# A change to a kernel

A Trainium2 kernel in raw Bass. Each change is traced through the code before it is run; then its result is given, and at the end why.

## The inputs

The reference program's inputs, by name, type and shape:

~~~text
dense_ctx: float32 [1024, 16]
ids: int32 [1024, 32]
tbl_0: float32 [1250, 64]
tbl_1: float32 [12500, 64]
tbl_2: float32 [12500, 64]
tbl_3: float32 [125000, 64]
tbl_4: float32 [125000, 64]
tbl_5: float32 [12500, 64]
tbl_6: float32 [125000, 64]
tbl_7: float32 [1250, 64]
tbl_8: float32 [1000, 64]
tbl_9: float32 [12500, 64]
tbl_10: float32 [1000, 64]
tbl_11: float32 [12500, 64]
tbl_12: float32 [1250, 64]
tbl_13: float32 [1000, 64]
tbl_14: float32 [12500, 64]
tbl_15: float32 [1250, 64]
tbl_16: float32 [1000, 64]
tbl_17: float32 [12500, 64]
tbl_18: float32 [1000, 64]
tbl_19: float32 [1250, 64]
tbl_20: float32 [1250, 64]
tbl_21: float32 [1000, 64]
tbl_22: float32 [1000, 64]
tbl_23: float32 [12500, 64]
tbl_24: float32 [1000, 64]
tbl_25: float32 [1250, 64]
tbl_26: float32 [1250, 64]
tbl_27: float32 [1250, 64]
tbl_28: float32 [1000, 64]
tbl_29: float32 [1000, 64]
tbl_30: float32 [1000, 64]
tbl_31: float32 [1000, 64]
W_top1: float32 [208, 512]
b_top1: float32 [512]
W_top2: float32 [512, 256]
b_top2: float32 [256]
W_top3: float32 [256, 1]
L0_rec_W1: float32 [128, 1024]
L0_rec_b1: float32 [128]
L0_rec_W2: float32 [128, 2048]
L0_rec_b2: float32 [128]
~~~

## The kernel

This version passes the check below.

~~~python
import concourse.bass as bass
from concourse import mybir
from contextlib import ExitStack
B = 1024
F = 32
D = 64
O = 128
H = 64
DENSE = 16
HID1, HID2 = 512, 256
P = 128
CB = 8
N = CB * D
CHUNKS = B // CB
PAIRS = CHUNKS // 2
BT = B // P
GS = P // F
PAIR_GATHERS = 2 * CB // GS
WRAP = F + F // 2
ROW = B * D
SH = P // F
K1 = (F // 2) // SH
HALF = F // 2
GH, GM = 16, 8
NI, NJ = H // GH, F // GM
PLAIN, SPLIT = (0, 2), (1, 3)
SPLIT_J = (NJ, NJ - 1)
REM = 2 * HALF
def build_dlrm(nc, a):
    fp32 = mybir.dt.float32
    fp32r = mybir.dt.float32r
    i32 = mybir.dt.int32
    ALU = mybir.AluOpType
    ACT = mybir.ActivationFunctionType
    ctx = ExitStack()
    with ctx:
        def sb(name, shape, dt=fp32):
            return ctx.enter_context(nc.sbuf_tensor(name, shape, dt))
        def ps(name, shape):
            return ctx.enter_context(nc.psum_tensor(name, shape, fp32))
        def sem(name):
            return ctx.enter_context(nc.semaphore(name))
        emb = nc.dram_tensor("emb_rows", [WRAP, ROW], fp32, kind="Internal")
        ids_n = sb("ids_n", [PAIRS, GS, PAIR_GATHERS, F], i32)
        ids_f = sb("ids_f", [PAIRS, PAIR_GATHERS, F * GS])
        table_row = sb("table_row", [P, 1])
        idx_all = sb("idx_all", [P, PAIR_GATHERS, PAIRS], i32)
        idx = sb("idx", [P, PAIR_GATHERS], i32)
        gathered = sb("gathered", [P, PAIR_GATHERS, D])
        w1T = sb("w1T", [P, K1, O])
        w1remT = [sb(f"w1remT_{s}", [3 * REM, O], fp32r) for s in range(2)]
        w2T = sb("w2T", [P, len(PLAIN) * NJ, O])
        w2full = sb("w2full", [P, O])
        w2hi = sb("w2hi", [P, len(SPLIT) * NJ, O], fp32r)
        w2lo = sb("w2lo", [P, len(SPLIT) * NJ, O], fp32r)
        w16hi = sb("w16hi", [P, HALF], fp32r)
        bias1 = sb("bias1", [P, 1])
        bias2 = sb("bias2", [P, 1])
        ident = sb("ident", [P, P])
        h0 = [sb(f"h0_{s}", [P, N]) for s in range(2)]
        h0shift = [sb(f"h0shift_{s}", [P, K1, N]) for s in range(2)]
        rem_a = sb("rem_a", [REM, N])
        rem_b = sb("rem_b", [REM, N])
        rem_prod = sb("rem_prod", [REM, N])
        rem_parts = sb("rem_parts", [3 * REM, N], fp32r)
        prod1 = [sb(f"prod1_{s}", [P, K1, N]) for s in range(2)]
        x1 = [sb(f"x1_{s}", [P, N]) for s in range(2)]
        x1rep = [sb(f"x1rep_{s}", [P, NI, N]) for s in range(2)]
        h0rep = [sb(f"h0rep_{s}", [P, NJ, N]) for s in range(2)]
        prod2 = [sb(f"prod2_{n}", [P, NJ, N]) for n in range(len(PLAIN))]
        prod2s = [sb(f"prod2s_{n}", [P, NJ, N]) for n in range(len(SPLIT))]
        prod2hi = [sb(f"prod2hi_{n}", [P, NJ, N], fp32r) for n in range(len(SPLIT))]
        prod2lo = [sb(f"prod2lo_{n}", [P, NJ, N], fp32r) for n in range(len(SPLIT))]
        z1 = sb("z1", [P, B])
        z2 = sb("z2", [P, B])
        dense_n = sb("dense_n", [P, BT, DENSE])
        denseT = sb("denseT", [DENSE, B])
        wt1a = sb("wt1a", [P, HID1])
        wt1b = sb("wt1b", [P, HID1])
        wt1c = sb("wt1c", [DENSE, HID1])
        wt2 = sb("wt2", [P, HID1 // P, HID2])
        wt3 = sb("wt3", [P, HID2 // P])
        bt1 = sb("bt1", [P, HID1 // P])
        bt2 = sb("bt2", [P, HID2 // P])
        hid1 = sb("hid1", [P, HID1 // P, N])
        hid2 = sb("hid2", [P, HID2 // P, N])
        y = sb("y", [1, B])
        acc1 = [ps(f"acc1_{s}", [P, N]) for s in range(2)]
        acc2 = [ps(f"acc2_{s}", [P, N]) for s in range(2)]
        tp = [ps(f"tp_{s}", [P, N]) for s in range(2)]
        weights_in = sem("weights_in")
        ids_in = sem("ids_in")
        ids_float = sem("ids_float")
        ids_turned = sem("ids_turned")
        idx_all_ready = sem("idx_all_ready")
        idx_ready = sem("idx_ready")
        lookups_begun = sem("lookups_begun")
        rows_gathered = sem("rows_gathered")
        emb_stored = sem("emb_stored")
        ident_zero = sem("ident_zero")
        ident_ready = sem("ident_ready")
        weights_grouped = sem("weights_grouped")
        weight_step = sem("weight_step")
        tp_filled = sem("tp_filled")
        tp_copied = sem("tp_copied")
        h0_in = [sem(f"h0_in_{s}") for s in range(2)]
        h0rep_in = [sem(f"h0rep_in_{s}") for s in range(2)]
        x1rep_in = [sem(f"x1rep_in_{s}") for s in range(2)]
        rem_in = sem("rem_in")
        rem_prod_ready = sem("rem_prod_ready")
        rem_hi_ready = sem("rem_hi_ready")
        prod1_ready = sem("prod1_ready")
        plain_ready = sem("plain_ready")
        split_ready = sem("split_ready")
        hi_ready = sem("hi_ready")
        lo_ready = sem("lo_ready")
        plain_used = sem("plain_used")
        split_used = sem("split_used")
        acc1_ready = sem("acc1_ready")
        x1_ready = sem("x1_ready")
        z2_ready = sem("z2_ready")
        hid1_mm = sem("hid1_mm")
        hid1_ready = sem("hid1_ready")
        hid2_mm = sem("hid2_mm")
        hid2_ready = sem("hid2_ready")
        y_mm = sem("y_mm")
        y_ready = sem("y_ready")
        y_stored = sem("y_stored")
        WEIGHT_DMAS = 12
        STORES = 16 * 2
        w1n = x1rep[0][:, 0:2, :].rearrange("o a n -> o (a n)")
        w2n = x1rep[1][:, :, :].rearrange("o a n -> o (a n)")
        w1fold = x1rep[0][:, 2, :]
        w16 = x1rep[0][:, 3, 0:HALF]
        w1rem = [x1rep[0][:, 3, P * (s + 1):P * (s + 1) + 3 * REM] for s in range(2)]
        w2r = prod2[0][:, :, :].rearrange("o i (j hm) -> o i j hm", j=NJ)
        transposes = [(w1fold[:, k * P:(k + 1) * P], P, w1T[:, k, :], None) for k in range(K1)]
        transposes += [(w1rem[s], 3 * REM, w1remT[s][:, :], None) for s in range(2)]
        for n, i in enumerate(PLAIN):
            transposes += [(w2r[:, i, j, :], P, w2T[:, NJ * n + j, :], None) for j in range(NJ)]
        for n, i in enumerate(SPLIT):
            transposes += [(w2r[:, i, j, :], P, w2hi[:, NJ * n + j, :], w2lo[:, NJ * n + j, :])
                           for j in range(SPLIT_J[n])]
        transposes += [(w2r[:, SPLIT[-1], NJ - 1, :], P, w2full[:, :], None)]
        transposes += [(dense_n[:, t, :], DENSE, denseT[:, t * P:(t + 1) * P], None) for t in range(BT)]
        def software_pipeline(eng, step):
            step(0, 0, 0, True, False)
            step(1, 0, 1, True, False)
            with eng.Fori(1, PAIRS - 1) as pair:
                step(2 * pair, pair, 0, False, False)
                step(2 * pair + 1, pair, 1, False, False)
            step(CHUNKS - 2, PAIRS - 1, 0, False, True)
            step(CHUNKS - 1, PAIRS - 1, 1, False, True)
        block = ctx.enter_context(nc.Block())
        @block.gpsimd
        def _(pool):
            nc.gpsimd.memset(ident[:, :], 0.0).then_inc(ident_zero, 1)
            pool.wait_ge(ident_zero, 1)
            nc.gpsimd.affine_select(out=ident[:, :], in_=ident[:, :], compare_op=ALU.not_equal, fill=1.0,
                                    base=0, pattern=[[-1, P]], channel_multiplier=1).then_inc(ident_ready, 1)
            pool.wait_ge(idx_all_ready, 1)
            with pool.Fori(0, PAIRS) as pair:
                nc.gpsimd.tensor_copy(idx[:, :].unsqueeze(2), idx_all[:, :, bass.ds(pair, 1)]).then_inc(idx_ready, 1)
                pool.wait_ge(idx_ready, pair + 1)
                pool.sem_inc(lookups_begun, 1)
                for g in range(PAIR_GATHERS):
                    nc.gpsimd.indirect_dma_start(
                        out=gathered[:, g, :], out_offset=None, in_=a["tables"],
                        in_offset=bass.IndirectOffsetOnAxis(ap=idx[:, g:g + 1], axis=0)).then_inc(rows_gathered, 16)
                pool.wait_ge(rows_gathered, 16 * PAIR_GATHERS * pair + 16 * PAIR_GATHERS)
                at = pair * (2 * N)
                for f0, nf in ((0, F), (F, WRAP - F)):
                    dst = bass.AP(emb, f0 * ROW + at, [[ROW, nf], [PAIR_GATHERS * D, GS], [1, PAIR_GATHERS * D]])
                    pool.dma_start(dst, gathered[0:nf * GS, :, :]).then_inc(emb_stored, 16)
                pool.wait_ge(emb_stored, STORES * pair + STORES)
        @block.sync
        def _(sp):
            sp.dma_start(ids_n[:, :, :, :], a["ids"].rearrange("(r q g) f -> r q g f", q=GS, g=PAIR_GATHERS)
                         ).then_inc(ids_in, 16)
            sp.dma_start(table_row[:, :], a["table_rows"]).then_inc(ids_in, 16)
            sp.dma_start(w1n, a["L0_rec_W1"]).then_inc(weights_in, 16)
            sp.dma_start(w2n, a["L0_rec_W2"]).then_inc(weights_in, 16)
            sp.dma_start(bias1[:, :], a["L0_rec_b1"].rearrange("(p one) -> p one", one=1)).then_inc(weights_in, 16)
            sp.dma_start(bias2[:, :], a["L0_rec_b2"].rearrange("(p one) -> p one", one=1)).then_inc(weights_in, 16)
            sp.dma_start(dense_n[:, :, :], a["dense_ctx"].rearrange("(t p) c -> p t c", p=P)).then_inc(weights_in, 16)
            sp.dma_start(wt1a[H:P, :], a["W_top1"][0:O - H, :]).then_inc(weights_in, 16)
            sp.dma_start(wt1b[:, :], a["W_top1"][O - H:2 * O - H, :]).then_inc(weights_in, 16)
            sp.dma_start(wt1c[:, :], a["W_top1"][2 * O - H:2 * O - H + DENSE, :]).then_inc(weights_in, 16)
            sp.dma_start(wt2[:, :, :], a["W_top2"].rearrange("(k p) n -> p k n", p=P)).then_inc(weights_in, 16)
            with nc.allow_non_contiguous_dma(reason="short columns of biases"):
                sp.dma_start(wt3[:, :], a["W_top3"].rearrange("(k p) one -> p (k one)", p=P)).then_inc(weights_in, 16)
                sp.dma_start(bt1[:, :], a["b_top1"].rearrange("(k p) -> p k", p=P)).then_inc(weights_in, 16)
                sp.dma_start(bt2[:, :], a["b_top2"].rearrange("(k p) -> p k", p=P)).then_inc(weights_in, 16)
            def load_h0(col, s):
                sp.dma_start(h0[s][:, :], bass.AP(emb, col, [[0, SH], [ROW, F], [1, N]])).then_inc(h0_in[s], 16)
                for k in range(K1):
                    src = bass.AP(emb, SH * k * ROW + col, [[ROW, SH], [ROW, F], [1, N]])
                    sp.dma_start(h0shift[s][:, k, :], src).then_inc(h0_in[s], 16)
            def load_rem(col):
                for t, f0 in ((rem_a, 0), (rem_b, HALF)):
                    src = bass.AP(emb, f0 * ROW + col, [[N, 2], [ROW, HALF], [1, N]])
                    sp.dma_start(t[:, :], src).then_inc(rem_in, 16)
            def load_h0rep(col, s):
                for j in range(NJ):
                    src = bass.AP(emb, GM * j * ROW + col, [[0, GH], [ROW, GM], [1, N]])
                    sp.dma_start(h0rep[s][:, j, :], src).then_inc(h0rep_in[s], 16)
            def replicate_x1(s):
                for i in range(NI):
                    src = x1[s][GH * i:GH * (i + 1), :].unsqueeze(1).to_broadcast([GH, GM, N])
                    sp.dma_start(x1rep[s][:, i, :], src).then_inc(x1rep_in[s], 16)
            sp.wait_ge(emb_stored, STORES)
            load_rem(0)
            load_h0(0, 0)
            load_h0(N, 1)
            load_h0rep(0, 0)
            load_h0rep(N, 1)
            sp.wait_ge(x1_ready, 1)
            replicate_x1(0)
            def step(c, pair, s, first, last):
                if not last and s == 0:
                    sp.wait_ge(emb_stored, STORES * pair + 2 * STORES)
                if first and s == 0:
                    sp.wait_ge(prod1_ready, 1)
                else:
                    sp.wait_ge(plain_ready, len(PLAIN) * c)
                if not last:
                    load_h0((c + 2) * N, s)
                    if s == 0:
                        load_rem((c + 2) * N)
                if not (last and s == 1):
                    sp.wait_ge(x1_ready, c + 2)
                    replicate_x1(1 - s)
                if not last:
                    sp.wait_ge(plain_ready, len(PLAIN) * c + len(PLAIN))
                    load_h0rep((c + 2) * N, s)
            software_pipeline(sp, step)
            sp.wait_ge(y_ready, 2)
            sp.dma_start(a["out"].rearrange("b one -> one b"), y[:, :]).then_inc(y_stored, 16)
            sp.wait_ge(y_stored, 16)
        @block.vector
        def _(dve):
            dve.wait_ge(ids_in, 32)
            nc.vector.tensor_copy(ids_f[:, :, :].rearrange("r g (f q) -> r g f q", q=GS),
                                  ids_n[:, :, :, :].rearrange("r q g f -> r g f q")).then_inc(ids_float, 1)
            dve.wait_ge(ids_turned, 1)
            nc.vector.tensor_scalar(idx_all[:, :, :], tp[0][:, 0:PAIR_GATHERS * PAIRS].rearrange(
                "p (g r) -> p g r", g=PAIR_GATHERS), table_row[:, :], None, ALU.add).then_inc(idx_all_ready, 1)
            dve.wait_ge(weights_in, 16 * WEIGHT_DMAS)
            for s in range(K1 * SH):
                for i0, n in ((0, F - s), (F - s, s)):
                    if n == 0:
                        continue
                    m0 = (i0 + s) % F
                    ij, ji = i0 * F + m0, m0 * F + i0
                    dst = w1fold[:, s * F + i0:s * F + i0 + n]
                    x = w1n[:, ij:ij + (n - 1) * (F + 1) + 1:F + 1]
                    if s == 0:
                        nc.vector.tensor_copy(dst, x)
                    else:
                        nc.vector.tensor_tensor(dst, x, w1n[:, ji:ji + (n - 1) * (F + 1) + 1:F + 1], ALU.add)
            ij, ji = HALF, HALF * F
            nc.vector.tensor_tensor(w16, w1n[:, ij:ij + (HALF - 1) * (F + 1) + 1:F + 1],
                                    w1n[:, ji:ji + (HALF - 1) * (F + 1) + 1:F + 1], ALU.add).then_inc(weight_step, 1)
            for s in range(2):
                last = nc.vector.memset(w1rem[s], 0.0)
            last.then_inc(weight_step, 1)
            dve.wait_ge(weight_step, 2)
            nc.vector.tensor_copy(w16hi[:, :], w16).then_inc(weight_step, 1)
            dve.wait_ge(weight_step, 3)
            for u in range(2):
                c0 = HALF * u
                nc.vector.tensor_copy(w1rem[u][:, c0:c0 + HALF], w16hi[:, :].bitcast(fp32))
                nc.vector.tensor_tensor(w1rem[u][:, REM + c0:REM + c0 + HALF], w16, w16hi[:, :].bitcast(fp32),
                                        ALU.subtract)
                nc.vector.tensor_copy(w1rem[u][:, 2 * REM + c0:2 * REM + c0 + HALF], w16hi[:, :].bitcast(fp32))
            for i in range(NI):
                for j in range(NJ):
                    src = w2n.rearrange("o (i hh jm) -> o i hh jm", i=NI, hh=GH)[:, i, :, GM * j:GM * (j + 1)]
                    last = nc.vector.tensor_copy(w2r[:, i, j, :].rearrange("o (hh mm) -> o hh mm", hh=GH), src)
            last.then_inc(weights_grouped, 1)
            parts = 0
            for n, (_, rows, dst, lo) in enumerate(transposes):
                dve.wait_ge(tp_filled, n + 1)
                src = tp[n % 2][0:rows, 0:P]
                if lo is None:
                    nc.vector.tensor_copy(dst, src).then_inc(tp_copied, 1)
                else:
                    parts += 1
                    nc.vector.tensor_copy(dst, src).then_inc(weight_step, 1)
                    dve.wait_ge(weight_step, 3 + parts)
                    nc.vector.tensor_tensor(lo, src, dst.bitcast(fp32), ALU.subtract).then_inc(tp_copied, 1)
            def remainder_products(pair):
                dve.wait_ge(rem_in, 32 * pair + 32)
                nc.vector.tensor_tensor(rem_prod[:, :], rem_a[:, :], rem_b[:, :], ALU.mult).then_inc(rem_prod_ready, 1)
            def products1(pair, s):
                dve.wait_ge(h0_in[s], 16 * (K1 + 1) * pair + 16 * (K1 + 1))
                return nc.vector.tensor_tensor(prod1[s][:, :, :], h0shift[s][:, :, :],
                                               h0[s][:, :].unsqueeze(1).to_broadcast([P, K1, N]), ALU.mult)
            def remainder_lo(pair):
                dve.wait_ge(rem_hi_ready, pair + 1)
                return nc.vector.tensor_tensor(rem_parts[2 * REM:3 * REM, :], rem_prod[:, :],
                                               rem_parts[0:REM, :].bitcast(fp32), ALU.subtract)
            remainder_products(0)
            products1(0, 0)
            remainder_lo(0).then_inc(prod1_ready, 1)
            def step(c, pair, s, first, last):
                if not last and s == 1:
                    dve.wait_ge(acc1_ready, c + 1)
                    remainder_products(pair + 1)
                    products1(pair + 1, 0)
                    remainder_lo(pair + 1).then_inc(prod1_ready, 1)
                elif s == 0:
                    if not first:
                        dve.wait_ge(acc1_ready, c)
                    products1(pair, 1).then_inc(prod1_ready, 1)
                dve.wait_ge(h0rep_in[s], 16 * NJ * pair + 16 * NJ)
                dve.wait_ge(x1rep_in[s], 16 * NI * pair + 16 * NI)
                def products2(dst, i):
                    return nc.vector.tensor_tensor(dst[:, :, :], h0rep[s][:, :, :],
                                                   x1rep[s][:, i, :].unsqueeze(1).to_broadcast([P, NJ, N]), ALU.mult)
                for n in range(2):
                    if not (first and s == 0):
                        dve.wait_ge(split_used, 2 * c + (n - 1))
                    products2(prod2s[n], SPLIT[n]).then_inc(split_ready, 1)
                    if not (first and s == 0):
                        dve.wait_ge(plain_used, 2 * c + (n - 1))
                    products2(prod2[n], PLAIN[n]).then_inc(plain_ready, 1)
                    dve.wait_ge(hi_ready, 2 * c + (n + 1))
                    m = SPLIT_J[n]
                    nc.vector.tensor_tensor(prod2lo[n][:, 0:m, :], prod2s[n][:, 0:m, :], prod2hi[n][:, 0:m, :].bitcast(fp32),
                                            ALU.subtract).then_inc(lo_ready, 1)
            software_pipeline(dve, step)
        @block.tensor
        def _(pe):
            pe.wait_ge(ident_ready, 1)
            pe.wait_ge(ids_float, 1)
            for g in range(PAIR_GATHERS):
                mm = nc.tensor.transpose(tp[0][:, g * PAIRS:(g + 1) * PAIRS], ids_f[:, g, :],
                                         ident[0:PAIRS, 0:PAIRS])
            mm.then_inc(ids_turned, 1)
            pe.wait_ge(idx_all_ready, 1)
            pe.wait_ge(weights_in, 16 * WEIGHT_DMAS)
            pe.wait_ge(weights_grouped, 1)
            for n, (src, rows, _, _) in enumerate(transposes):
                if n >= 2:
                    pe.wait_ge(tp_copied, n - 1)
                nc.tensor.transpose(tp[n % 2][0:rows, 0:P], src, ident[:, :]).then_inc(tp_filled, 1)
            pe.wait_ge(tp_copied, len(transposes))
            def layer1(s):
                for k in range(K1):
                    nc.tensor.matmul(acc1[s][:, :], w1T[:, k, :], prod1[s][:, k, :], start=(k == 0), stop=False)
                nc.tensor.matmul(acc1[s][:, :], w1remT[s][:, :], rem_parts[:, :],
                                 start=False, stop=True).then_inc(acc1_ready, 1)
            pe.wait_ge(prod1_ready, 1)
            layer1(0)
            def step(c, pair, s, first, last):
                if not (last and s == 1):
                    pe.wait_ge(prod1_ready, c + 2)
                    if not (first and s == 0):
                        pe.wait_ge(x1_ready, c)
                    layer1(1 - s)
                if not first:
                    pe.wait_ge(z2_ready, c - 1)
                for n in range(2):
                    pe.wait_ge(plain_ready, 2 * c + (n + 1))
                    for j in range(NJ):
                        mm = nc.tensor.matmul(acc2[s][:, :], w2T[:, NJ * n + j, :], prod2[n][:, j, :],
                                              start=(n == 0 and j == 0), stop=False)
                    mm.then_inc(plain_used, 1)
                    pe.wait_ge(lo_ready, 2 * c + (n + 1))
                    for j in range(NJ):
                        k = NJ * n + j
                        if j >= SPLIT_J[n]:
                            mm = nc.tensor.matmul(acc2[s][:, :], w2full[:, :], prod2s[n][:, j, :], start=False, stop=True)
                            continue
                        nc.tensor.matmul(acc2[s][:, :], w2lo[:, k, :], prod2hi[n][:, j, :], start=False, stop=False)
                        nc.tensor.matmul(acc2[s][:, :], w2hi[:, k, :], prod2lo[n][:, j, :], start=False, stop=False)
                        mm = nc.tensor.matmul(acc2[s][:, :], w2hi[:, k, :], prod2hi[n][:, j, :],
                                              start=False, stop=False)
                    mm.then_inc(split_used, 1)
            software_pipeline(pe, step)
            pe.wait_ge(x1_ready, CHUNKS)
            pe.wait_ge(z2_ready, CHUNKS)
            for half in range(2):
                cols = slice(half * N, (half + 1) * N)
                for m in range(HID1 // P):
                    n = half * (HID1 // P) + m
                    mc = slice(m * P, (m + 1) * P)
                    if n >= 2:
                        pe.wait_ge(hid1_ready, n - 1)
                    nc.tensor.matmul(acc1[m % 2][:, :], wt1b[:, mc], z2[:, cols], start=True, stop=False)
                    nc.tensor.matmul(acc1[m % 2][:, :], wt1a[H:P, mc], z1[H:P, cols], start=False, stop=False)
                    nc.tensor.matmul(acc1[m % 2][:, :], wt1c[:, mc], denseT[:, cols], start=False,
                                     stop=True).then_inc(hid1_mm, 1)
                pe.wait_ge(hid1_ready, (half + 1) * (HID1 // P))
                for m in range(HID2 // P):
                    if half:
                        pe.wait_ge(hid2_ready, half * (HID2 // P))
                    for k in range(HID1 // P):
                        mm = nc.tensor.matmul(acc2[m % 2][:, :], wt2[:, k, m * P:(m + 1) * P], hid1[:, k, :],
                                              start=(k == 0), stop=(k == HID1 // P - 1))
                    mm.then_inc(hid2_mm, 1)
                pe.wait_ge(hid2_ready, (half + 1) * (HID2 // P))
                for k in range(HID2 // P):
                    mm = nc.tensor.matmul(tp[half][0:1, :], wt3[:, k:k + 1], hid2[:, k, :],
                                          start=(k == 0), stop=(k == HID2 // P - 1))
                mm.then_inc(y_mm, 1)
        @block.scalar
        def _(act):
            def reduce_relu(acc, bias, out, z, c, ready):
                for b in range(CB):
                    cols = slice(b * D, (b + 1) * D)
                    ins = nc.scalar.activation(out[:, cols], acc[:, cols], ACT.Relu, bias=bias[:, :],
                                               accum_out=z[:, bass.ds(c * CB + b, 1)])
                ins.then_inc(ready, 1)
            def remainder_hi(pair):
                act.wait_ge(rem_prod_ready, pair + 1)
                nc.scalar.copy(rem_parts[0:REM, :], rem_prod[:, :])
                nc.scalar.copy(rem_parts[REM:2 * REM, :], rem_prod[:, :]).then_inc(rem_hi_ready, 1)
            act.wait_ge(weights_in, 16 * WEIGHT_DMAS)
            remainder_hi(0)
            act.wait_ge(acc1_ready, 1)
            reduce_relu(acc1[0], bias1, x1[0], z1, 0, x1_ready)
            def step(c, pair, s, first, last):
                def product_hi(n):
                    act.wait_ge(split_ready, 2 * c + (n + 1))
                    if not (first and s == 0):
                        act.wait_ge(split_used, 2 * c + (n - 1))
                    m = SPLIT_J[n]
                    nc.scalar.copy(prod2hi[n][:, 0:m, :], prod2s[n][:, 0:m, :]).then_inc(hi_ready, 1)
                if not last and s == 1:
                    remainder_hi(pair + 1)
                product_hi(0)
                if not (first and s == 0):
                    act.wait_ge(split_used, 2 * c)
                    reduce_relu(acc2[1 - s], bias2, acc2[1 - s], z2, c - 1, z2_ready)
                if not (last and s == 1):
                    act.wait_ge(acc1_ready, c + 2)
                    if not (first and s == 0):
                        act.wait_ge(x1rep_in[1 - s], 16 * NI * (pair + s))
                    reduce_relu(acc1[1 - s], bias1, x1[1 - s], z1, c + 1, x1_ready)
                product_hi(1)
            software_pipeline(act, step)
            act.wait_ge(split_used, 2 * CHUNKS)
            reduce_relu(acc2[1], bias2, acc2[1], z2, CHUNKS - 1, z2_ready)
            for half in range(2):
                for m in range(HID1 // P):
                    n = half * (HID1 // P) + m
                    act.wait_ge(hid1_mm, n + 1)
                    if half and m == 0:
                        act.wait_ge(hid2_mm, HID2 // P)
                    nc.scalar.activation(hid1[:, m, :], acc1[m % 2][:, :], ACT.Relu,
                                         bias=bt1[:, m:m + 1]).then_inc(hid1_ready, 1)
                for m in range(HID2 // P):
                    act.wait_ge(hid2_mm, half * (HID2 // P) + m + 1)
                    if half and m == 0:
                        act.wait_ge(y_mm, 1)
                    nc.scalar.activation(hid2[:, m, :], acc2[m % 2][:, :], ACT.Relu,
                                         bias=bt2[:, m:m + 1]).then_inc(hid2_ready, 1)
                act.wait_ge(y_mm, half + 1)
                nc.scalar.copy(y[0:1, half * N:(half + 1) * N], tp[half][0:1, :]).then_inc(y_ready, 1)
def kernel(**inputs):
    import numpy as _np
    import concourse.bacc as _bacc
    from concourse import mybir as _mybir
    from concourse.bass_utils import run_bass_kernel_spmd as _run
    nc = _bacc.Bacc("TRN2", target_bir_lowering=False, num_devices=1)
    tables = [_np.asarray(inputs.pop(f"tbl_{f}")) for f in range(F)]
    first_row = _np.cumsum([0] + [t.shape[0] for t in tables[:-1]])
    inputs["tables"] = _np.concatenate(tables, axis=0)
    inputs["table_rows"] = _np.repeat(first_row.astype(_np.float32), GS)[:, None]
    arrays, aps = {}, {}
    for name, value in inputs.items():
        v = _np.ascontiguousarray(value)
        arrays[f"in_{name}"] = v
        aps[name] = nc.dram_tensor(f"in_{name}", v.shape, _mybir.dt.from_np(v.dtype), kind="ExternalInput").ap()
    aps["out"] = nc.dram_tensor("out_y", (B, 1), _mybir.dt.float32, kind="ExternalOutput").ap()
    build_dlrm(nc, aps)
    r = _run(nc, [arrays], core_ids=[0])
    return r.results[0]["out_y"]
~~~

## The check

Each version is built for the chip and then run in the instruction-level simulator with its race detector on. The run must end, and the outputs must be finite and agree with the reference within bounds. A version can fail by a data race, a semaphore race, a deadlock, NaN or inf, wrong values, a read of memory that it has not written, or a refusal by the build. The simulator fills memory that was never written with NaN and refuses most reads of bytes that still belong to an earlier tile.

## Change 1, to the kernel above

~~~diff
--- before.py
+++ after.py
@@ -8,6 +8,7 @@
 H = 64
 DENSE = 16
 HID1, HID2 = 512, 256
+M1, M2 = HID1 // 128, HID2 // 128
 P = 128
 CB = 8
 N = CB * D
@@ -48,7 +49,7 @@
         idx = sb("idx", [P, PAIR_GATHERS], i32)
         gathered = sb("gathered", [P, PAIR_GATHERS, D])
         w1T = sb("w1T", [P, K1, O])
-        w1remT = [sb(f"w1remT_{s}", [3 * REM, O], fp32r) for s in range(2)]
+        w1remT = sb("w1remT", [3 * REM, 2, O], fp32r)
         w2T = sb("w2T", [P, len(PLAIN) * NJ, O])
         w2full = sb("w2full", [P, O])
         w2hi = sb("w2hi", [P, len(SPLIT) * NJ, O], fp32r)
@@ -77,17 +78,18 @@
         denseT = sb("denseT", [DENSE, B])
         wt1a = sb("wt1a", [P, HID1])
         wt1b = sb("wt1b", [P, HID1])
-        wt1c = sb("wt1c", [DENSE, HID1])
         wt2 = sb("wt2", [P, HID1 // P, HID2])
         wt3 = sb("wt3", [P, HID2 // P])
         bt1 = sb("bt1", [P, HID1 // P])
         bt2 = sb("bt2", [P, HID2 // P])
-        hid1 = sb("hid1", [P, HID1 // P, N])
-        hid2 = sb("hid2", [P, HID2 // P, N])
+        hid1 = [prod2[h] for h in range(2)]
+        hid2 = [prod1[h] for h in range(2)]
         y = sb("y", [1, B])
         acc1 = [ps(f"acc1_{s}", [P, N]) for s in range(2)]
         acc2 = [ps(f"acc2_{s}", [P, N]) for s in range(2)]
         tp = [ps(f"tp_{s}", [P, N]) for s in range(2)]
+        top_acc = [acc1[0], acc1[1], tp[0], tp[1]]
+        w1_in = sem("w1_in")
         weights_in = sem("weights_in")
         ids_in = sem("ids_in")
         ids_float = sem("ids_float")
@@ -97,9 +99,11 @@
         lookups_begun = sem("lookups_begun")
         rows_gathered = sem("rows_gathered")
         emb_stored = sem("emb_stored")
+        wt1a_zero = sem("wt1a_zero")
         ident_zero = sem("ident_zero")
         ident_ready = sem("ident_ready")
-        weights_grouped = sem("weights_grouped")
+        w1_folded = sem("w1_folded")
+        w2_grouped = sem("w2_grouped")
         weight_step = sem("weight_step")
         tp_filled = sem("tp_filled")
         tp_copied = sem("tp_copied")
@@ -119,14 +123,13 @@
         acc1_ready = sem("acc1_ready")
         x1_ready = sem("x1_ready")
         z2_ready = sem("z2_ready")
-        hid1_mm = sem("hid1_mm")
-        hid1_ready = sem("hid1_ready")
-        hid2_mm = sem("hid2_mm")
-        hid2_ready = sem("hid2_ready")
+        dense_placed = sem("dense_placed")
+        top_mm = sem("top_mm")
+        top_ready = sem("top_ready")
         y_mm = sem("y_mm")
         y_ready = sem("y_ready")
         y_stored = sem("y_stored")
-        WEIGHT_DMAS = 12
+        WEIGHT_DMAS = 11
         STORES = 16 * 2
         w1n = x1rep[0][:, 0:2, :].rearrange("o a n -> o (a n)")
         w2n = x1rep[1][:, :, :].rearrange("o a n -> o (a n)")
@@ -134,15 +137,20 @@
         w16 = x1rep[0][:, 3, 0:HALF]
         w1rem = [x1rep[0][:, 3, P * (s + 1):P * (s + 1) + 3 * REM] for s in range(2)]
         w2r = prod2[0][:, :, :].rearrange("o i (j hm) -> o i j hm", j=NJ)
-        transposes = [(w1fold[:, k * P:(k + 1) * P], P, w1T[:, k, :], None) for k in range(K1)]
-        transposes += [(w1rem[s], 3 * REM, w1remT[s][:, :], None) for s in range(2)]
-        for n, i in enumerate(PLAIN):
-            transposes += [(w2r[:, i, j, :], P, w2T[:, NJ * n + j, :], None) for j in range(NJ)]
+        def four(t):
+            return t.rearrange("p k o -> p (k o)")
+        turns1 = [([w1fold[:, k * P:(k + 1) * P] for k in range(K1)], P, [(0, K1 * P, four(w1T[:, :, :]), None)]),
+                  (w1rem, 3 * REM, [(0, 2 * P, four(w1remT[:, :, :]), None)])]
+        turns2 = [([w2r[:, i, j, :] for j in range(NJ)], P,
+                   [(0, NJ * P, four(w2T[:, NJ * n:NJ * (n + 1), :]), None)]) for n, i in enumerate(PLAIN)]
         for n, i in enumerate(SPLIT):
-            transposes += [(w2r[:, i, j, :], P, w2hi[:, NJ * n + j, :], w2lo[:, NJ * n + j, :])
-                           for j in range(SPLIT_J[n])]
-        transposes += [(w2r[:, SPLIT[-1], NJ - 1, :], P, w2full[:, :], None)]
-        transposes += [(dense_n[:, t, :], DENSE, denseT[:, t * P:(t + 1) * P], None) for t in range(BT)]
+            m, k = SPLIT_J[n], NJ * n
+            parts = [(0, m * P, four(w2hi[:, k:k + m, :]), four(w2lo[:, k:k + m, :]))]
+            if m < NJ:
+                parts.append((m * P, NJ * P, w2full[:, :], None))
+            turns2.append(([w2r[:, i, j, :] for j in range(NJ)], P, parts))
+        turns2 += [([dense_n[:, 4 * h + t, :] for t in range(4)], DENSE,
+                    [(0, N, denseT[:, h * N:(h + 1) * N], None)]) for h in range(2)]
         def software_pipeline(eng, step):
             step(0, 0, 0, True, False)
             step(1, 0, 1, True, False)
@@ -154,6 +162,7 @@
         block = ctx.enter_context(nc.Block())
         @block.gpsimd
         def _(pool):
+            nc.gpsimd.memset(wt1a[0:H, :], 0.0).then_inc(wt1a_zero, 1)
             nc.gpsimd.memset(ident[:, :], 0.0).then_inc(ident_zero, 1)
             pool.wait_ge(ident_zero, 1)
             nc.gpsimd.affine_select(out=ident[:, :], in_=ident[:, :], compare_op=ALU.not_equal, fill=1.0,
@@ -178,14 +187,15 @@
             sp.dma_start(ids_n[:, :, :, :], a["ids"].rearrange("(r q g) f -> r q g f", q=GS, g=PAIR_GATHERS)
                          ).then_inc(ids_in, 16)
             sp.dma_start(table_row[:, :], a["table_rows"]).then_inc(ids_in, 16)
-            sp.dma_start(w1n, a["L0_rec_W1"]).then_inc(weights_in, 16)
+            sp.dma_start(w1n, a["L0_rec_W1"]).then_inc(w1_in, 16)
             sp.dma_start(w2n, a["L0_rec_W2"]).then_inc(weights_in, 16)
             sp.dma_start(bias1[:, :], a["L0_rec_b1"].rearrange("(p one) -> p one", one=1)).then_inc(weights_in, 16)
             sp.dma_start(bias2[:, :], a["L0_rec_b2"].rearrange("(p one) -> p one", one=1)).then_inc(weights_in, 16)
             sp.dma_start(dense_n[:, :, :], a["dense_ctx"].rearrange("(t p) c -> p t c", p=P)).then_inc(weights_in, 16)
             sp.dma_start(wt1a[H:P, :], a["W_top1"][0:O - H, :]).then_inc(weights_in, 16)
             sp.dma_start(wt1b[:, :], a["W_top1"][O - H:2 * O - H, :]).then_inc(weights_in, 16)
-            sp.dma_start(wt1c[:, :], a["W_top1"][2 * O - H:2 * O - H + DENSE, :]).then_inc(weights_in, 16)
+            sp.wait_ge(wt1a_zero, 1)
+            sp.dma_start(wt1a[0:DENSE, :], a["W_top1"][2 * O - H:2 * O - H + DENSE, :]).then_inc(weights_in, 16)
             sp.dma_start(wt2[:, :, :], a["W_top2"].rearrange("(k p) n -> p k n", p=P)).then_inc(weights_in, 16)
             with nc.allow_non_contiguous_dma(reason="short columns of biases"):
                 sp.dma_start(wt3[:, :], a["W_top3"].rearrange("(k p) one -> p (k one)", p=P)).then_inc(weights_in, 16)
@@ -245,7 +255,7 @@
             dve.wait_ge(ids_turned, 1)
             nc.vector.tensor_scalar(idx_all[:, :, :], tp[0][:, 0:PAIR_GATHERS * PAIRS].rearrange(
                 "p (g r) -> p g r", g=PAIR_GATHERS), table_row[:, :], None, ALU.add).then_inc(idx_all_ready, 1)
-            dve.wait_ge(weights_in, 16 * WEIGHT_DMAS)
+            dve.wait_ge(w1_in, 16)
             for s in range(K1 * SH):
                 for i0, n in ((0, F - s), (F - s, s)):
                     if n == 0:
@@ -272,23 +282,22 @@
                 nc.vector.tensor_copy(w1rem[u][:, c0:c0 + HALF], w16hi[:, :].bitcast(fp32))
                 nc.vector.tensor_tensor(w1rem[u][:, REM + c0:REM + c0 + HALF], w16, w16hi[:, :].bitcast(fp32),
                                         ALU.subtract)
-                nc.vector.tensor_copy(w1rem[u][:, 2 * REM + c0:2 * REM + c0 + HALF], w16hi[:, :].bitcast(fp32))
-            for i in range(NI):
-                for j in range(NJ):
-                    src = w2n.rearrange("o (i hh jm) -> o i hh jm", i=NI, hh=GH)[:, i, :, GM * j:GM * (j + 1)]
-                    last = nc.vector.tensor_copy(w2r[:, i, j, :].rearrange("o (hh mm) -> o hh mm", hh=GH), src)
-            last.then_inc(weights_grouped, 1)
-            parts = 0
-            for n, (_, rows, dst, lo) in enumerate(transposes):
-                dve.wait_ge(tp_filled, n + 1)
-                src = tp[n % 2][0:rows, 0:P]
-                if lo is None:
-                    nc.vector.tensor_copy(dst, src).then_inc(tp_copied, 1)
-                else:
-                    parts += 1
-                    nc.vector.tensor_copy(dst, src).then_inc(weight_step, 1)
-                    dve.wait_ge(weight_step, 3 + parts)
-                    nc.vector.tensor_tensor(lo, src, dst.bitcast(fp32), ALU.subtract).then_inc(tp_copied, 1)
+                last = nc.vector.tensor_copy(w1rem[u][:, 2 * REM + c0:2 * REM + c0 + HALF], w16hi[:, :].bitcast(fp32))
+            last.then_inc(w1_folded, 1)
+            def store_turned(turns, n0):
+                parts = 0
+                for n, (_, rows, places) in enumerate(turns, n0):
+                    dve.wait_ge(tp_filled, n + 1)
+                    for c0, c1, dst, lo in places:
+                        src = tp[n % 2][0:rows, c0:c1]
+                        last = nc.vector.tensor_copy(dst, src)
+                        if lo is not None:
+                            parts += 1
+                            last.then_inc(weight_step, 1)
+                            dve.wait_ge(weight_step, 3 + parts)
+                            last = nc.vector.tensor_tensor(lo, src, dst.bitcast(fp32), ALU.subtract)
+                    last.then_inc(tp_copied, 1)
+            store_turned(turns1, 0)
             def remainder_products(pair):
                 dve.wait_ge(rem_in, 32 * pair + 32)
                 nc.vector.tensor_tensor(rem_prod[:, :], rem_a[:, :], rem_b[:, :], ALU.mult).then_inc(rem_prod_ready, 1)
@@ -303,6 +312,12 @@
             remainder_products(0)
             products1(0, 0)
             remainder_lo(0).then_inc(prod1_ready, 1)
+            dve.wait_ge(weights_in, 16 * WEIGHT_DMAS)
+            for i in range(NI):
+                src = w2n.rearrange("o (i hh j mm) -> o i j hh mm", i=NI, hh=GH, j=NJ)[:, i]
+                last = nc.vector.tensor_copy(w2r[:, i].rearrange("o j (hh mm) -> o j hh mm", hh=GH), src)
+            last.then_inc(w2_grouped, 1)
+            store_turned(turns2, len(turns1))
             def step(c, pair, s, first, last):
                 if not last and s == 1:
                     dve.wait_ge(acc1_ready, c + 1)
@@ -330,6 +345,10 @@
                     nc.vector.tensor_tensor(prod2lo[n][:, 0:m, :], prod2s[n][:, 0:m, :], prod2hi[n][:, 0:m, :].bitcast(fp32),
                                             ALU.subtract).then_inc(lo_ready, 1)
             software_pipeline(dve, step)
+            dve.wait_ge(x1_ready, CHUNKS)
+            nc.vector.memset(z1[0:H, :], 0.0).then_inc(weight_step, 1)
+            dve.wait_ge(weight_step, 3 + len(SPLIT) + 2)
+            nc.vector.tensor_copy(z1[0:DENSE, :], denseT[:, :]).then_inc(dense_placed, 1)
         @block.tensor
         def _(pe):
             pe.wait_ge(ident_ready, 1)
@@ -339,20 +358,26 @@
                                          ident[0:PAIRS, 0:PAIRS])
             mm.then_inc(ids_turned, 1)
             pe.wait_ge(idx_all_ready, 1)
-            pe.wait_ge(weights_in, 16 * WEIGHT_DMAS)
-            pe.wait_ge(weights_grouped, 1)
-            for n, (src, rows, _, _) in enumerate(transposes):
-                if n >= 2:
-                    pe.wait_ge(tp_copied, n - 1)
-                nc.tensor.transpose(tp[n % 2][0:rows, 0:P], src, ident[:, :]).then_inc(tp_filled, 1)
-            pe.wait_ge(tp_copied, len(transposes))
+            def turn(turns, n0):
+                for n, (sources, rows, _) in enumerate(turns, n0):
+                    if n >= 2:
+                        pe.wait_ge(tp_copied, n - 1)
+                    for k, src in enumerate(sources):
+                        mm = nc.tensor.transpose(tp[n % 2][0:rows, k * P:(k + 1) * P], src, ident[:, :])
+                    mm.then_inc(tp_filled, 1)
+            pe.wait_ge(w1_folded, 1)
+            turn(turns1, 0)
+            pe.wait_ge(tp_copied, len(turns1))
             def layer1(s):
                 for k in range(K1):
                     nc.tensor.matmul(acc1[s][:, :], w1T[:, k, :], prod1[s][:, k, :], start=(k == 0), stop=False)
-                nc.tensor.matmul(acc1[s][:, :], w1remT[s][:, :], rem_parts[:, :],
+                nc.tensor.matmul(acc1[s][:, :], w1remT[:, s, :], rem_parts[:, :],
                                  start=False, stop=True).then_inc(acc1_ready, 1)
             pe.wait_ge(prod1_ready, 1)
             layer1(0)
+            pe.wait_ge(w2_grouped, 1)
+            turn(turns2, len(turns1))
+            pe.wait_ge(tp_copied, len(turns1) + len(turns2))
             def step(c, pair, s, first, last):
                 if not (last and s == 1):
                     pe.wait_ge(prod1_ready, c + 2)
@@ -367,43 +392,45 @@
                         mm = nc.tensor.matmul(acc2[s][:, :], w2T[:, NJ * n + j, :], prod2[n][:, j, :],
                                               start=(n == 0 and j == 0), stop=False)
                     mm.then_inc(plain_used, 1)
+                    m = SPLIT_J[n]
+                    pe.wait_ge(hi_ready, 2 * c + (n + 1))
+                    for j in range(m):
+                        k = NJ * n + j
+                        nc.tensor.matmul(acc2[s][:, :], w2lo[:, k, :], prod2hi[n][:, j, :], start=False, stop=False)
+                        nc.tensor.matmul(acc2[s][:, :], w2hi[:, k, :], prod2hi[n][:, j, :], start=False, stop=False)
+                    if m < NJ:
+                        nc.tensor.matmul(acc2[s][:, :], w2full[:, :], prod2s[n][:, m, :], start=False, stop=False)
                     pe.wait_ge(lo_ready, 2 * c + (n + 1))
-                    for j in range(NJ):
+                    for j in range(m):
                         k = NJ * n + j
-                        if j >= SPLIT_J[n]:
-                            mm = nc.tensor.matmul(acc2[s][:, :], w2full[:, :], prod2s[n][:, j, :], start=False, stop=True)
-                            continue
-                        nc.tensor.matmul(acc2[s][:, :], w2lo[:, k, :], prod2hi[n][:, j, :], start=False, stop=False)
-                        nc.tensor.matmul(acc2[s][:, :], w2hi[:, k, :], prod2lo[n][:, j, :], start=False, stop=False)
-                        mm = nc.tensor.matmul(acc2[s][:, :], w2hi[:, k, :], prod2hi[n][:, j, :],
-                                              start=False, stop=False)
+                        mm = nc.tensor.matmul(acc2[s][:, :], w2hi[:, k, :], prod2lo[n][:, j, :],
+                                              start=False, stop=(n == 1 and j == m - 1))
                     mm.then_inc(split_used, 1)
             software_pipeline(pe, step)
-            pe.wait_ge(x1_ready, CHUNKS)
-            pe.wait_ge(z2_ready, CHUNKS)
-            for half in range(2):
-                cols = slice(half * N, (half + 1) * N)
-                for m in range(HID1 // P):
-                    n = half * (HID1 // P) + m
-                    mc = slice(m * P, (m + 1) * P)
-                    if n >= 2:
-                        pe.wait_ge(hid1_ready, n - 1)
-                    nc.tensor.matmul(acc1[m % 2][:, :], wt1b[:, mc], z2[:, cols], start=True, stop=False)
-                    nc.tensor.matmul(acc1[m % 2][:, :], wt1a[H:P, mc], z1[H:P, cols], start=False, stop=False)
-                    nc.tensor.matmul(acc1[m % 2][:, :], wt1c[:, mc], denseT[:, cols], start=False,
-                                     stop=True).then_inc(hid1_mm, 1)
-                pe.wait_ge(hid1_ready, (half + 1) * (HID1 // P))
-                for m in range(HID2 // P):
-                    if half:
-                        pe.wait_ge(hid2_ready, half * (HID2 // P))
-                    for k in range(HID1 // P):
-                        mm = nc.tensor.matmul(acc2[m % 2][:, :], wt2[:, k, m * P:(m + 1) * P], hid1[:, k, :],
-                                              start=(k == 0), stop=(k == HID1 // P - 1))
-                    mm.then_inc(hid2_mm, 1)
-                pe.wait_ge(hid2_ready, (half + 1) * (HID2 // P))
-                for k in range(HID2 // P):
-                    mm = nc.tensor.matmul(tp[half][0:1, :], wt3[:, k:k + 1], hid2[:, k, :],
-                                          start=(k == 0), stop=(k == HID2 // P - 1))
+            pe.wait_ge(dense_placed, 1)
+            for h in range(2):
+                cols = slice(h * N, (h + 1) * N)
+                pe.wait_ge(z2_ready, (h + 1) * CHUNKS // 2)
+                for m in range(M1):
+                    n, mc = h * M1 + m, slice(m * P, (m + 1) * P)
+                    if n >= len(top_acc):
+                        pe.wait_ge(top_ready, n - len(top_acc) + 1)
+                    acc = top_acc[n % len(top_acc)]
+                    nc.tensor.matmul(acc[:, :], wt1a[:, mc], z1[:, cols], start=True, stop=False)
+                    nc.tensor.matmul(acc[:, :], wt1b[:, mc], z2[:, cols], start=False, stop=True).then_inc(top_mm, 1)
+            for h in range(2):
+                for m in range(M2):
+                    n = 2 * M1 + h * M2 + m
+                    pe.wait_ge(top_ready, max((h + 1) * M1, n - len(top_acc) + 1))
+                    for k in range(M1):
+                        mm = nc.tensor.matmul(top_acc[n % len(top_acc)][:, :], wt2[:, k, m * P:(m + 1) * P],
+                                              hid1[h][:, k, :], start=(k == 0), stop=(k == M1 - 1))
+                    mm.then_inc(top_mm, 1)
+            for h in range(2):
+                pe.wait_ge(top_ready, 2 * M1 + (h + 1) * M2)
+                for k in range(M2):
+                    mm = nc.tensor.matmul(acc2[h][0:1, :], wt3[:, k:k + 1], hid2[h][:, k, :],
+                                          start=(k == 0), stop=(k == M2 - 1))
                 mm.then_inc(y_mm, 1)
         @block.scalar
         def _(act):
@@ -443,22 +470,16 @@
             software_pipeline(act, step)
             act.wait_ge(split_used, 2 * CHUNKS)
             reduce_relu(acc2[1], bias2, acc2[1], z2, CHUNKS - 1, z2_ready)
-            for half in range(2):
-                for m in range(HID1 // P):
-                    n = half * (HID1 // P) + m
-                    act.wait_ge(hid1_mm, n + 1)
-                    if half and m == 0:
-                        act.wait_ge(hid2_mm, HID2 // P)
-                    nc.scalar.activation(hid1[:, m, :], acc1[m % 2][:, :], ACT.Relu,
-                                         bias=bt1[:, m:m + 1]).then_inc(hid1_ready, 1)
-                for m in range(HID2 // P):
-                    act.wait_ge(hid2_mm, half * (HID2 // P) + m + 1)
-                    if half and m == 0:
-                        act.wait_ge(y_mm, 1)
-                    nc.scalar.activation(hid2[:, m, :], acc2[m % 2][:, :], ACT.Relu,
-                                         bias=bt2[:, m:m + 1]).then_inc(hid2_ready, 1)
-                act.wait_ge(y_mm, half + 1)
-                nc.scalar.copy(y[0:1, half * N:(half + 1) * N], tp[half][0:1, :]).then_inc(y_ready, 1)
+            for layer, (ms, bias, hid) in enumerate(((M1, bt1, hid1), (M2, bt2, hid2))):
+                for h in range(2):
+                    for m in range(ms):
+                        n = layer * 2 * M1 + h * ms + m
+                        act.wait_ge(top_mm, n + 1)
+                        nc.scalar.activation(hid[h][:, m, :], top_acc[n % len(top_acc)][:, :], ACT.Relu,
+                                             bias=bias[:, m:m + 1]).then_inc(top_ready, 1)
+            for h in range(2):
+                act.wait_ge(y_mm, h + 1)
+                nc.scalar.copy(y[0:1, h * N:(h + 1) * N], acc2[h][0:1, :]).then_inc(y_ready, 1)
 def kernel(**inputs):
     import numpy as _np
     import concourse.bacc as _bacc
~~~

### Trace

1. The diff, hunk by hunk.
- Constants: `M1, M2` = 4, 2.
- SBUF: `w1remT` becomes one tile `[96, 2, 128]`; `wt1c`, `hid1` and `hid2` go; `hid1` aliases `prod2`, `hid2` aliases `prod1`; `top_acc` names four PSUM tiles, `acc1` and `tp`.
- Semaphores: new `w1_in`, `wt1a_zero`, `w1_folded`, `w2_grouped`, `dense_placed`, `top_mm`, `top_ready`; `WEIGHT_DMAS` 12 to 11.
- `transposes` becomes `turns1` (2 entries) and `turns2` (6 entries), up to four transposes per `tp` tile.
- gpsimd: a memset of `wt1a[0:H, :]`. sync: `w1n` counts on `w1_in`; dense weights go to `wt1a[0:DENSE, :]`.
- vector: split weight preparation; after the pipeline, a fill of `z1[0:H, :]`.
- tensor: split turning, reordered split matmuls, new top layers.
- scalar: new top layers.

2. Does `weights_in` reach 16 * 11? The DMAs on it are `w2n`, `bias1`, `bias2`, `dense_n`, `wt1a[H:P]`, `wt1b`, `wt1a[0:DENSE]`, `wt2`, `wt3`, `bt1`, `bt2`: 11, so 176. `w1n` alone reaches `w1_in` 16. Closed.

3. Is the DMA into `wt1a[0:DENSE]` ordered after the memset? `sp.wait_ge(wt1a_zero, 1)` stands before it, and the memset is gpsimd's first instruction, waiting on nothing. Rows 0–15 hold dense weights, 16–63 zero, 64–127 `W_top1[0:64]`. The two other writers touch disjoint partitions.

4. Turning. `tp` is `[128, 512]` fp32, 2 KiB, one bank. Entry 0 fills four 128-column pieces of `tp[0]`; entry 1 fills `tp[1][0:96, 0:256]`, and `places` reads exactly 0:256. Entry 2 waits `tp_copied` 1, entry 3 waits 2, entry 7 waits 6. DVE waits `tp_filled` n + 1. Four transposes in a bank do not accumulate; the Trainium skill's PSUM page calls such packing fine. SPLIT entry n = 1 reads 0:384 into `w2hi[:, 4:7]` and 384:512 into `w2full`. Earlier use of `tp[0]` for the ids is closed by `pe.wait_ge(idx_all_ready, 1)`.

5. The grouping copy: source `"o (i hh j mm) -> o i j hh mm"` indexed at i gives o, 4, 16, 8; destination `"o j (hh mm) -> o j hh mm"` gives the same shape. Column i*512 + hh*32 + j*8 + mm is what the old slice took. Partition plus three dims, the rank of the existing `ids_f` copy.

6. Can an earlier `layer1(0)` let `replicate_x1(0)` overwrite weights? `x1rep[0]` holds `w1n`, `w1fold`, `w16`, `w1rem`. The chain is DVE's `prod1_ready` 1, after `store_turned(turns1, 0)`, then `acc1_ready` 1, then `x1_ready` 1, then the DMA. All readers of those bytes are finished by `tp_filled` 2. `w2n` sits in `x1rep[1]`, written only after `x1_ready` 2, which needs `layer1(1)` in PE's step 0, after `pe.wait_ge(tp_copied, len(turns1) + len(turns2))`. `w2r` in `prod2[0]` is overwritten by DVE's first step, after all `turns2` were filled. Closed.

7. Start-up order: DVE's `remainder_products(0)` needs `rem_in` 32, from sync after `emb_stored`; gpsimd needs `idx_all_ready`, which DVE gives before. `remainder_lo(0)` needs scalar, which waits only for `weights_in`. No cycle.

8. Pipeline. PE waits `hi_ready` 2c + n + 1 before reading `prod2hi[n]` and `prod2s[n]`; scalar incremented it after waiting `split_ready`, so `prod2s` is written. The `prod2lo` matmuls come after `lo_ready`. For n = 1, m = 3, the last matmul is j = 2 with stop true; `split_used` rises on it, after all earlier reads, since matmuls complete in program order. `start` is still only at n = 0, j = 0. Counts stay 2 per chunk.

9. The tail on DVE, quoted:
`dve.wait_ge(x1_ready, CHUNKS)`
`nc.vector.memset(z1[0:H, :], 0.0).then_inc(weight_step, 1)`
`dve.wait_ge(weight_step, 3 + len(SPLIT) + 2)`.
The wait asks for 3 + 2 + 2 = 7. What does `weight_step` reach?
- the `w16` add: 1;
- `last.then_inc` after the two `w1rem` memsets, outside the loop: 2 (the next line waits for 2);
- the `w16hi` copy: 3 (the next line waits for 3).

10. In `store_turned`, an increment occurs only where `lo is not None`. `turns1`: two places, both `None`, so none. `turns2`: PLAIN entries none; SPLIT n = 0 has one place with `lo`, value 4, wait `3 + parts` = 4; SPLIT n = 1 has one such place (384 columns), value 5, wait 5, and its `w2full` place has `None`; both dense entries `None`. The value entering the pipeline is 5.

11. Does the pipeline raise it? `remainder_products`, `products1`, `remainder_lo` and `products2` increment `rem_prod_ready`, `prod1_ready`, `split_ready`, `plain_ready` and `lo_ready`; no engine other than vector names `weight_step`. The tail memset makes it 6. The wait for 7 has no further increment behind it: the next instruction, the copy with `dense_placed`, stands after the wait on the same engine.

12. Consequence: DVE stops at 6 of 7. PE stops at `pe.wait_ge(dense_placed, 1)` after its pipeline. Scalar finishes the last `reduce_relu` and stops at `top_mm` 1. Sync stops at `y_ready` 2. The stop holds on every schedule.

13. Remaining places, briefly. The `x1_ready` wait before the memset itself is met: scalar raises it to 128 without the tail. `hid1[h]` over `prod2` would be written after `top_mm`, which follows PE's last `prod2` read; `hid2[h]` over `prod1` likewise. `acc2[h][0:1]` would follow `z2_ready` 128. Layer-two indices n = 8..11 wait `max(4, 5)`, then 6, then `max(8, 7)` = 8, and 8: consistent.

14. Weighing: buffers and orders before the tail close, by the chain in step 6 and the hi/lo waits in step 8. The one fault is the count in steps 9–11, certain and met after the whole pipeline has run. The forecast is a hang: the vector engine waits for `weight_step` 7 while only 6 increments exist.

Verdict before the run: it deadlocks (chance of passing: 3 in 100).

### Result

The version deadlocked.

~~~text
DeadlockException: Deadlock detected!
simulate(): machine quiescent with 18 timeline(s) still parked — deadlock:
  core 0 I-1321: parked on SemWait { wait: SyncWait { sync_type: semaphore, id: 138, ant_name: Some("top_mm"), wait_mode: sem_ge_imm, wait_value: Some(1), wait_reg: None }, receive_overhead_ns: 8 }
  core 0 I-1362: parked on SemWait { wait: SyncWait { sync_type: semaphore, id: 96, ant_name: Some("barrier_Pool_Activation_PE_DVE_SP_gather"), wait_mode: sem_ge_imm, wait_value: Some(4), wait_reg: None }, receive_overhead_ns: 8 }
[cut]
~~~

## Trying a fix

Steps 9 to 12 found this fault: `weight_step` stops at 6 under the wait for 3 + 2 + 2 = 7. The printed `top_mm` 1 is scalar's wait in step 12; vector's own line is likely among those cut. The wait must ask for 6.

~~~diff
--- before.py
+++ after.py
@@ -348,5 +348,5 @@
             dve.wait_ge(x1_ready, CHUNKS)
             nc.vector.memset(z1[0:H, :], 0.0).then_inc(weight_step, 1)
-            dve.wait_ge(weight_step, 3 + len(SPLIT) + 2)
+            dve.wait_ge(weight_step, 3 + len(SPLIT) + 1)
             nc.vector.tensor_copy(z1[0:DENSE, :], denseT[:, :]).then_inc(dense_placed, 1)
         @block.tensor
~~~

The count 3 + 2 + 1 = 6 is reached only with the tail memset, so the copy into `z1[0:DENSE, :]` still waits for the zeros, and `dense_placed` releases the tensor engine. The new risk is the top layers, which now run for the first time. Their `top_ready` counts and the aliased `hid1` and `hid2` close by the trace's step 13, and `denseT` is ordered through `tp_copied` 8 and later `acc1_ready` waits. A pass is likely. Chance of passing: 91 in 100.

The patched version passed the check.

The run confirms that a wait for 6 ends the hang and that the top layers then give values within bounds; the patched version was not run on a chip. The patch cures the fault. The memset's increment is the sixth, so the copy into `z1[0:DENSE, :]` still follows the zeros, and nothing of the change is given up. That the vector engine's own line is among those left out remains a guess, since no printed line names `weight_step`. The try also leans on step 13 for all the `top_ready` counts, but that step counts only the waits of layer two. Layer one waits for n - 3 from n = 4 on, and the output waits for 10 and 12; the scalar engine's one increment for each of the 12 indices meets these too.

## Why change 1 failed

A wait for at least a count on a semaphore that only rises is met only if increments that add up to that count can run without standing, directly or through other waits, behind the wait itself. Increments of the waiting engine count where they come before the wait, as all six do here. Before the change, `dve.wait_ge(weight_step, 3 + parts)` took its term from `parts`, which rises beside each increment in the loop over the transposes. The new tail wait writes its total out by hand instead, and its last term must count just the memset above it.

On a chip (not run) the same unsatisfiable wait would hang; the Trainium skill's hang-debugging page lists unsatisfiable semaphore waits as a cause.

The trace in hindsight. The forecast was right. Steps 9 to 11 decided it, and the patched version, which differs only in that wait's value, passes. Step 12's scalar stop is in the message; its vector, tensor and sync stops are not in the printed part. Step 7 is false where it says that scalar "waits only for `weights_in`": `remainder_hi(0)` also waits for `rem_prod_ready` 1. The vector engine raises that in `remainder_products(0)`, before `remainder_lo(0)`, so the step's finding of no cycle stands. Step 11 is wrong in a detail: `lo_ready` is raised by the subtraction into `prod2lo[n]`, which stands in the vector engine's `step` outside the four functions named; its finding that the pipeline leaves `weight_step` at 5 holds. The pass settles the doubts closed in steps 2 to 8 and 13 for the simulator only.

To carry over. When a change adds a wait on a semaphore, add up every increment that can execute before the wait is passed, including those under a condition that holds and the one on the instruction just before the wait, and compare the total with the wait's value.
